# Stencil tail: every Y1/Y2 group gets its own buffer and load semaphore, the ACT gating order moves earlier, and the second add for group 1 goes from the Pool queue to the Vector engine

A Trainium2 kernel in raw Bass, reviewed for correctness before it was run.

## The reference

~~~python
import numpy as np
import jax
import jax.numpy as jnp
def _softmax(x, axis=-1):
    return jax.nn.softmax(x, axis=axis)
def _gelu(x):
    return jax.nn.gelu(x, approximate=True)
def _silu(x):
    return jax.nn.silu(x)
def _sigmoid(x):
    return jax.nn.sigmoid(x)
def _layernorm(x, axis=-1, eps=1e-05):
    m = jnp.mean(x, axis=axis, keepdims=True)
    v = jnp.var(x, axis=axis, keepdims=True)
    return (x - m) / jnp.sqrt(v + eps)
def _scatter_add(tgt, idx, src, axis=0):
    return tgt.at[idx].add(src)
def _segment_sum(src, seg, n):
    return jax.ops.segment_sum(src, seg, n)
kernel_name = 'mk_cond_seq_d2_seqx_r4_0108dc'
def setup_inputs(seed: int=0):
    np.random.seed(seed)
    _w = jnp.asarray
    def _rec_inputs():
        import jax
        import jax.numpy as jnp
        _rk = jax.random.key(seed)
        x = -0.0002928 + 1 * jax.random.normal(jax.random.fold_in(_rk, 1), (8, 256, 256), jnp.float32)
        _lenS = 256 - jax.random.randint(jax.random.fold_in(_rk, 7), (8,), 0, max(1, 256 // 4) + 1, jnp.int32)
        _lenS2 = 256 - jax.random.randint(jax.random.fold_in(_rk, 8), (8,), 0, max(1, 256 // 4) + 1, jnp.int32)
        itok_B_6_14 = jax.random.randint(jax.random.fold_in(_rk, 11), (8,), 6, 15, jnp.int32)
        condB_dt = jax.random.uniform(jax.random.fold_in(_rk, 12), (8,), jnp.float32, 0.0, 0.981965)
        return (x, itok_B_6_14, condB_dt)
    x, itok_B_6_14, condB_dt = _rec_inputs()
    def _L0_cond_setup():
        import jax, jax.numpy as jnp
        import numpy as np
        D = 256
        E = 8
        FF = 1024
        TOPK = 2
        S = 32
        SE = 64
        SH = 128
        B, T = (2, 512)
        def _forward(x, subject_ids, ln_g, ln_b, subj_emb, hyp_w1, hyp_b1, hyp_w2, hyp_b2, sty_w1, sty_b1, sty_w2, sty_b2, router_w, exp_w1, exp_b1, exp_w2, exp_b2):
            mu = x.mean(-1, keepdims=True)
            var = x.var(-1, keepdims=True)
            h = (x - mu) * jax.lax.rsqrt(var + 1e-05) * ln_g + ln_b
            m_t = h.mean(1, keepdims=True)
            v_t = h.var(1, keepdims=True)
            h_norm = (h - m_t) * jax.lax.rsqrt(v_t + 1e-08)
            se = subj_emb[subject_ids]
            hyp = jax.nn.relu(se @ hyp_w1 + hyp_b1) @ hyp_w2 + hyp_b2
            sty = jax.nn.relu(hyp @ sty_w1 + sty_b1) @ sty_w2 + sty_b2
            gamma, beta = jnp.split(sty, 2, axis=-1)
            gamma = jax.nn.softplus(gamma) + 1e-08
            h = h_norm * gamma[:, None, :] + beta[:, None, :]
            h_flat = h.reshape(-1, D)
            probs = jax.nn.softmax(h_flat @ router_w, axis=-1)
            gates, idx = jax.lax.top_k(probs, TOPK)
            gates = gates / gates.sum(-1, keepdims=True)
            N = h_flat.shape[0]
            combine = jnp.zeros((N, E), h_flat.dtype).at[jnp.arange(N)[:, None], idx].add(gates)
            hid = jax.nn.relu(jnp.einsum('nd,edf->nef', h_flat, exp_w1) + exp_b1)
            eout = jnp.einsum('nef,efd->ned', hid, exp_w2) + exp_b2
            y = jnp.einsum('ned,ne->nd', eout, combine)
            return x + y.reshape(x.shape)
        key = jax.random.key(seed)
        ks = jax.random.split(key, 16)
        n = lambda k, sh, s=0.02: jax.random.normal(k, sh, dtype=jnp.float32) * s
        return {'x': jax.random.normal(ks[0], (B, T, D), dtype=jnp.float32), 'subject_ids': jax.random.randint(ks[1], (B,), 0, S), 'ln_g': jnp.ones((D,), jnp.float32), 'ln_b': jnp.zeros((D,), jnp.float32), 'subj_emb': n(ks[2], (S, SE)), 'hyp_w1': n(ks[3], (SE, SH), 1.0 / np.sqrt(SE)), 'hyp_b1': jnp.zeros((SH,), jnp.float32), 'hyp_w2': n(ks[4], (SH, SH), 1.0 / np.sqrt(SH)), 'hyp_b2': jnp.zeros((SH,), jnp.float32), 'sty_w1': n(ks[5], (SH, SH // 2), 1.0 / np.sqrt(SH)), 'sty_b1': jnp.zeros((SH // 2,), jnp.float32), 'sty_w2': n(ks[6], (SH // 2, 2 * D), 1.0 / np.sqrt(SH // 2)), 'sty_b2': jnp.zeros((2 * D,), jnp.float32), 'router_w': n(ks[7], (D, E), 1.0 / np.sqrt(D)), 'exp_w1': n(ks[8], (E, D, FF), 1.0 / np.sqrt(D)), 'exp_b1': jnp.zeros((E, FF), jnp.float32), 'exp_w2': n(ks[9], (E, FF, D), 1.0 / np.sqrt(FF)), 'exp_b2': jnp.zeros((E, D), jnp.float32)}
    _L0_cond_all = _L0_cond_setup()
    _L0_cond_in = {k: v for k, v in _L0_cond_all.items() if k in ('ln_g', 'ln_b', 'subj_emb', 'hyp_w1', 'hyp_b1', 'hyp_w2', 'hyp_b2', 'sty_w1', 'sty_b1', 'sty_w2', 'sty_b2', 'router_w', 'exp_w1', 'exp_b1', 'exp_w2', 'exp_b2')}
    del _L0_cond_all
    def _L1_cond_setup():
        import jax, jax.numpy as jnp
        import numpy as np
        B, NX, NY = (16, 256, 256)
        def _grad(f, axis):
            fm = jnp.moveaxis(f, axis, -1)
            g = (jnp.roll(fm, -1, -1) - jnp.roll(fm, 1, -1)) * 0.5
            g0 = (-3.0 * fm[..., 0] + 4.0 * fm[..., 1] - fm[..., 2]) * 0.5
            gN = (3.0 * fm[..., -1] - 4.0 * fm[..., -2] + fm[..., -3]) * 0.5
            g = g.at[..., 0].set(g0).at[..., -1].set(gN)
            return jnp.moveaxis(g, -1, axis)
        def _grad2(f, axis):
            fm = jnp.moveaxis(f, axis, -1)
            g = jnp.roll(fm, -1, -1) - 2.0 * fm + jnp.roll(fm, 1, -1)
            g0 = 2.0 * fm[..., 0] - 5.0 * fm[..., 1] + 4.0 * fm[..., 2] - fm[..., 3]
            gN = 2.0 * fm[..., -1] - 5.0 * fm[..., -2] + 4.0 * fm[..., -3] - fm[..., -4]
            g = g.at[..., 0].set(g0).at[..., -1].set(gN)
            return jnp.moveaxis(g, -1, axis)
        key = jax.random.key(seed)
        k1, k2, k3, k4 = jax.random.split(key, 4)
        f = jax.random.uniform(k1, (B, NX, NY), dtype=jnp.float32)
        A_grid = jax.random.normal(k2, (2, NX, NY), dtype=jnp.float32)
        B_grid = jax.random.uniform(k3, (3, NX, NY), dtype=jnp.float32)
        dt = jax.random.uniform(k4, (B,), dtype=jnp.float32)
        return {'f': f, 'A_grid': A_grid, 'B_grid': B_grid, 'dt': dt}
    _L1_cond_all = _L1_cond_setup()
    _L1_cond_in = {k: v for k, v in _L1_cond_all.items() if k in ('A_grid', 'B_grid')}
    del _L1_cond_all
    return {'x': x, 'itok_B_6_14': itok_B_6_14, 'condB_dt': condB_dt, 'L0_cond_ln_g': _L0_cond_in['ln_g'], 'L0_cond_ln_b': _L0_cond_in['ln_b'], 'L0_cond_subj_emb': _L0_cond_in['subj_emb'], 'L0_cond_hyp_w1': _L0_cond_in['hyp_w1'], 'L0_cond_hyp_b1': _L0_cond_in['hyp_b1'], 'L0_cond_hyp_w2': _L0_cond_in['hyp_w2'], 'L0_cond_hyp_b2': _L0_cond_in['hyp_b2'], 'L0_cond_sty_w1': _L0_cond_in['sty_w1'], 'L0_cond_sty_b1': _L0_cond_in['sty_b1'], 'L0_cond_sty_w2': _L0_cond_in['sty_w2'], 'L0_cond_sty_b2': _L0_cond_in['sty_b2'], 'L0_cond_router_w': _L0_cond_in['router_w'], 'L0_cond_exp_w1': _L0_cond_in['exp_w1'], 'L0_cond_exp_b1': _L0_cond_in['exp_b1'], 'L0_cond_exp_w2': _L0_cond_in['exp_w2'], 'L0_cond_exp_b2': _L0_cond_in['exp_b2'], 'L1_cond_A_grid': _L1_cond_in['A_grid'], 'L1_cond_B_grid': _L1_cond_in['B_grid']}
def reference(x, itok_B_6_14, condB_dt, L0_cond_ln_g, L0_cond_ln_b, L0_cond_subj_emb, L0_cond_hyp_w1, L0_cond_hyp_b1, L0_cond_hyp_w2, L0_cond_hyp_b2, L0_cond_sty_w1, L0_cond_sty_b1, L0_cond_sty_w2, L0_cond_sty_b2, L0_cond_router_w, L0_cond_exp_w1, L0_cond_exp_b1, L0_cond_exp_w2, L0_cond_exp_b2, L1_cond_A_grid, L1_cond_B_grid):
    import jax
    import jax.numpy as jnp
    def _L0_cond_ref(x, subject_ids, ln_g, ln_b, subj_emb, hyp_w1, hyp_b1, hyp_w2, hyp_b2, sty_w1, sty_b1, sty_w2, sty_b2, router_w, exp_w1, exp_b1, exp_w2, exp_b2):
        import jax, jax.numpy as jnp
        import numpy as np
        D = 256
        E = 8
        FF = 1024
        TOPK = 2
        S = 32
        SE = 64
        SH = 128
        B, T = (2, 512)
        def _forward(x, subject_ids, ln_g, ln_b, subj_emb, hyp_w1, hyp_b1, hyp_w2, hyp_b2, sty_w1, sty_b1, sty_w2, sty_b2, router_w, exp_w1, exp_b1, exp_w2, exp_b2):
            mu = x.mean(-1, keepdims=True)
            var = x.var(-1, keepdims=True)
            h = (x - mu) * jax.lax.rsqrt(var + 1e-05) * ln_g + ln_b
            m_t = h.mean(1, keepdims=True)
            v_t = h.var(1, keepdims=True)
            h_norm = (h - m_t) * jax.lax.rsqrt(v_t + 1e-08)
            se = subj_emb[subject_ids]
            hyp = jax.nn.relu(se @ hyp_w1 + hyp_b1) @ hyp_w2 + hyp_b2
            sty = jax.nn.relu(hyp @ sty_w1 + sty_b1) @ sty_w2 + sty_b2
            gamma, beta = jnp.split(sty, 2, axis=-1)
            gamma = jax.nn.softplus(gamma) + 1e-08
            h = h_norm * gamma[:, None, :] + beta[:, None, :]
            h_flat = h.reshape(-1, D)
            probs = jax.nn.softmax(h_flat @ router_w, axis=-1)
            gates, idx = jax.lax.top_k(probs, TOPK)
            gates = gates / gates.sum(-1, keepdims=True)
            N = h_flat.shape[0]
            combine = jnp.zeros((N, E), h_flat.dtype).at[jnp.arange(N)[:, None], idx].add(gates)
            hid = jax.nn.relu(jnp.einsum('nd,edf->nef', h_flat, exp_w1) + exp_b1)
            eout = jnp.einsum('nef,efd->ned', hid, exp_w2) + exp_b2
            y = jnp.einsum('ned,ne->nd', eout, combine)
            return x + y.reshape(x.shape)
        return _forward(x, subject_ids, ln_g, ln_b, subj_emb, hyp_w1, hyp_b1, hyp_w2, hyp_b2, sty_w1, sty_b1, sty_w2, sty_b2, router_w, exp_w1, exp_b1, exp_w2, exp_b2)
    def _L1_cond_ref(f, A_grid, B_grid, dt):
        import jax, jax.numpy as jnp
        import numpy as np
        B, NX, NY = (16, 256, 256)
        def _grad(f, axis):
            fm = jnp.moveaxis(f, axis, -1)
            g = (jnp.roll(fm, -1, -1) - jnp.roll(fm, 1, -1)) * 0.5
            g0 = (-3.0 * fm[..., 0] + 4.0 * fm[..., 1] - fm[..., 2]) * 0.5
            gN = (3.0 * fm[..., -1] - 4.0 * fm[..., -2] + fm[..., -3]) * 0.5
            g = g.at[..., 0].set(g0).at[..., -1].set(gN)
            return jnp.moveaxis(g, -1, axis)
        def _grad2(f, axis):
            fm = jnp.moveaxis(f, axis, -1)
            g = jnp.roll(fm, -1, -1) - 2.0 * fm + jnp.roll(fm, 1, -1)
            g0 = 2.0 * fm[..., 0] - 5.0 * fm[..., 1] + 4.0 * fm[..., 2] - fm[..., 3]
            gN = 2.0 * fm[..., -1] - 5.0 * fm[..., -2] + 4.0 * fm[..., -3] - fm[..., -4]
            g = g.at[..., 0].set(g0).at[..., -1].set(gN)
            return jnp.moveaxis(g, -1, axis)
        Af = A_grid[None] * f[:, None]
        Bf = B_grid[None] * f[:, None]
        gradv_Af = _grad(Af[:, 0], 1) + _grad(Af[:, 1], 2)
        gradvv_Bf = _grad2(Bf[:, 0], 1) + _grad2(Bf[:, 1], 2) + _grad(_grad(Bf[:, 2], 2), 1) + _grad(_grad(Bf[:, 2], 1), 2)
        df = -gradv_Af + gradvv_Bf * 0.5
        f_new = f + df * dt[:, None, None]
        return jnp.maximum(f_new, 0.0)
    x = _L0_cond_ref(x, itok_B_6_14, L0_cond_ln_g, L0_cond_ln_b, L0_cond_subj_emb, L0_cond_hyp_w1, L0_cond_hyp_b1, L0_cond_hyp_w2, L0_cond_hyp_b2, L0_cond_sty_w1, L0_cond_sty_b1, L0_cond_sty_w2, L0_cond_sty_b2, L0_cond_router_w, L0_cond_exp_w1, L0_cond_exp_b1, L0_cond_exp_w2, L0_cond_exp_b2)
    x = _L1_cond_ref(x, L1_cond_A_grid, L1_cond_B_grid, condB_dt)
    return x
_drawn_inputs = setup_inputs
def setup_inputs(seed=0):
    import zlib
    import numpy as np
    out = dict(_drawn_inputs(seed))
    spreads = {'L0_cond_ln_g': (1.0, 0.2),
     'L0_cond_ln_b': (0.0, 0.1),
     'L0_cond_hyp_b1': (0.0, 0.1),
     'L0_cond_hyp_b2': (0.0, 0.1),
     'L0_cond_sty_b1': (0.0, 0.1),
     'L0_cond_sty_b2': (0.0, 0.1),
     'L0_cond_exp_b1': (0.0, 0.1),
     'L0_cond_exp_b2': (0.0, 0.1)}
    factors = {}
    for name, (base, spread) in spreads.items():
        noise = np.random.default_rng([zlib.crc32(name.encode()), seed]).standard_normal(out[name].shape)
        drawn = base * np.exp(spread * noise) if base else spread * noise
        out[name] = jnp.asarray(drawn.astype(out[name].dtype))
    for name, factor in factors.items():
        out[name] = (out[name] * factor).astype(out[name].dtype)
    return out
~~~

## The kernel before

This version passed the check below.

Parts that the change does not touch are left out, as marked.

~~~python
from contextlib import ExitStack
import numpy as np
import concourse.bass as bass
from concourse import mybir
ALU = mybir.AluOpType
ACT = mybir.ActivationFunctionType
F32 = mybir.dt.float32
F32R = mybir.dt.float32r
BF16 = mybir.dt.bfloat16
I32 = mybir.dt.int32
AX_X = mybir.AxisListType.X
P = 128
NB, T, D = 8, 256, 256
N = NB * T
NJ = N // P
KD = D // P
E, FF, TOPK = 8, 1024, 2
S_SUB, SE, SH = 32, 64, 128
FB = FF // P
ST = 256
TB = ST // P
ROWS = N * TOPK // P
NC = ROWS + E - 1
PAIRS, SINGLES = ROWS // TB, E - 1
NS = PAIRS + SINGLES
BANKS = FB // 2
EMPTY = 8192.0
C_IDENT = 0
C_PART = C_IDENT + P
C_BEFORE = C_PART + 2
C_EXPERT = C_BEFORE + P
C_SLOT = C_EXPERT + NJ * E
C_FRONT = C_SLOT + 2 * NS * E
C_D1 = C_FRONT
C_D2 = C_D1 + KD * T
C_EDGE = C_D2 + KD * T
C_ALL = C_EDGE + 24
# ... lines 38 to 53 left out
def constants():
# ... lines 55 to 58 left out
    c[:, C_EXPERT:C_EXPERT + NJ * E] = np.tile(np.arange(E), NJ)
# ... lines 60 to 73 left out
SMALL = {}
# ... lines 75 to 79 left out
SMALL_ALL = sum(v[1] for v in SMALL.values())
B1_ALL = E * FB
def pack(inputs):
# ... lines 83 to 85 left out
    for name, (rows, cols, at) in SMALL.items():
        a = np.asarray(inputs["L0_cond_" + name])
        if name == "router_w":
            a = a.reshape(KD, P, E).transpose(1, 0, 2)
        elif a.ndim == 1 and cols > 1:
            a = a.reshape(cols, P).T
        out[:rows, at:at + cols] = a.reshape(rows, cols)
    return out
def moe_then_stencil(nc, x, ids, dt, exp_w1, exp_b1, exp_w2, exp_b2, a_grid, b_grid, small, consts, out):
    h_rows = nc.dram_tensor("h_rows", (N, D), F32, kind="Internal").ap()
    y_rows = nc.dram_tensor("y_rows", (TOPK * N, D), F32, kind="Internal").ap()
    ctx = ExitStack()
    with ctx:
        def sb(name, shape, dt_=F32):
            return ctx.enter_context(nc.sbuf_tensor(name, shape, dt_))
        def sem(name):
            return ctx.enter_context(nc.semaphore(name))
        psum = ctx.enter_context(nc.psum_tensor("psum", [P, 8, 512], F32))
# ... lines 104 to 121 left out
        with ExitStack() as phase:
            def own(name, shape, dt_=F32):
                return phase.enter_context(nc.sbuf_tensor(name, shape, dt_))
# ... lines 125 to 137 left out
        with ExitStack() as phase:
            def own(name, shape, dt_=F32):
                return phase.enter_context(nc.sbuf_tensor(name, shape, dt_))
# ... lines 141 to 181 left out
            eq = own("eq", [P, NJ, E])
            cand = own("cand", [P, NJ, E])
            least = own("least", [P, NJ])
            oh = own("oh", [P, TOPK, NJ, E])
            lg2 = own("lg2", [P, NJ, E])
            gap = own("gap", [P, NJ])
            e2 = own("e2", [P, NJ])
            den = own("den", [P, NJ])
            m_bf = own("m_bf", [P, NJ, E], BF16)
            cnt_i = own("cnt_i", [P, E], I32)
            tl_i = own("tl_i", [P, 2, E], I32)
            tl_f = own("tl_f", [P, 2, E])
            t_end = own("t_end", [P, 2, E])
            t_off = own("t_off", [P, 2, E])
            base = own("base", [P, E])
            room = own("room", [P, E])
            jump = own("jump", [P, E])
            late = own("late", [P, NJ, E])
            pos = own("pos", [P, NJ, E])
            pick = own("pick", [P, TOPK, NJ, E])
            slot_f = own("slot_f", [P, TOPK * NJ])
            slot_i = own("slot_i", [P, TOPK * NJ], I32)
            low_i = own("low_i", [P, TOPK * NJ], I32)
            col_i = own("col_i", [P, TOPK * NJ], I32)
            low_f = own("low_f", [P, TOPK * NJ], BF16)
            col_f = own("col_f", [P, TOPK * NJ], BF16)
            row_of = own("row_of", [P, P, TOPK * NJ], BF16)
            col_of = own("col_of", [P, NC, TOPK * NJ], BF16)
            tile_of = own("tile_of", [P, TOPK * NJ], BF16)
            e_cmp = own("e_cmp", [1, 2, NS, E])
            e_sum = own("e_sum", [1, NS])
            num_i = own("num_i", [P, NC], I32)
            num_f = own("num_f", [P, NC])
        def part(name):
            rows, cols, at = SMALL[name]
            return small_sb[0:rows, at:at + cols]
        rw_sb = part("router_w").rearrange("p (k e) -> p k e", k=KD)
        emb, hw1, hw2, sw1, sw2 = (part(n) for n in ("subj_emb", "hyp_w1", "hyp_w2", "sty_w1", "sty_w2"))
        hb1, hb2, sbi1, sbi2 = (part(n) for n in ("hyp_b1", "hyp_b2", "sty_b1", "sty_b2"))
        ln_gain, ln_offset = part("ln_g"), part("ln_b")
        with ExitStack() as phase:
            def own(name, shape, dt_=F32):
                return phase.enter_context(nc.sbuf_tensor(name, shape, dt_))
            Y1, Y2, F0, FV, FD, GG, GF, PA, PB, CC, U1, U2, PP, PQ, SM, OUT = (
                [own(f"{n}_{par}", [P, 4 * D])[:, :] for par in range(2)]
                for n in ("t_y1", "t_y2", "t_f0", "t_f", "t_fd", "t_keep", "t_kept", "t_a0f", "t_b2f", "t_d1b2f",
                          "t_u1", "t_b0f", "t_pf", "t_qf", "t_cols", "t_out"))
            edge_p = own("edge_p", [P, 2, 2, 4, 2, 4])
        x_in = [sem(f"x_in{i}") for i in range(4)]
        ident_in, cst_in = sem("ident_in"), sem("cst_in")
        sty_in = sem("sty_in")
        exp_in = sem("exp_in")
        grid_in = sem("grid_in")
        chain = sem("chain")
        half_set = sem("half_set")
        var1_ok = sem("var1_ok")
        rs1_ok = sem("rs1_ok")
        z_ok = sem("z_ok")
        fwd_t = sem("fwd_t")
        pre_ok = sem("pre_ok")
        var2_ok = sem("var2_ok")
        rs2_ok = sem("rs2_ok")
        aff_ok, ht_ok = sem("aff_ok"), sem("ht_ok")
        eye_ok, iota_ok = sem("eye_ok"), sem("iota_ok")
        back_t = sem("back_t")
        htok_ok, htok_late = sem("htok_ok"), sem("htok_late")
        hrows_out = sem("hrows_out")
        sty_pe = sem("sty_pe")
        sty_act = sem("sty_act")
        sty_dve = sem("sty_dve")
        gap_ok = sem("gap_ok")
        e2_ok = sem("e2_ok")
        m_ok = sem("m_ok")
        rank_ok = sem("rank_ok")
        ohcol_ok = sem("ohcol_ok")
        tok0_ok, tok_ok = sem("tok0_ok"), sem("tok_ok")
        ohrow_ok = sem("ohrow_ok")
        perm_mm = sem("perm_mm")
        e_ok = sem("e_ok")
        w1_in = [sem(f"w1_in{i}") for i in range(2)]
        w2_in = [sem(f"w2_in{i}") for i in range(2)]
        w1_hi, w1_lo, w2_hi, w2_lo = sem("w1_hi"), sem("w1_lo"), sem("w2_hi"), sem("w2_lo")
        h_hi, h_lo = sem("h_hi"), sem("h_lo")
        b1_ok = sem("b1_ok")
        l1_done, relu_ok, hid_hi, hid_lo, l2_done = (sem("l1_done"), sem("relu_ok"), sem("hid_hi"),
                                                     sem("hid_lo"), sem("l2_done"))
        pool_go = sem("pool_go")
        tr_done, y_ok = sem("tr_done"), sem("y_ok")
        l2_half, y_half = sem("l2_half"), sem("y_half")
        src_ok, dst_ok = sem("src_ok"), sem("dst_ok")
        rows_in = [sem(f"rows_in{i}") for i in range(2)]
        y_out = [sem(f"y_out{i}") for i in range(2)]
        y_in = [[sem(f"y{c}_in{i}") for i in range(2)] for c in range(TOPK)]
        y_first = [[sem(f"y{c}_first{i}") for i in range(2)] for c in range(TOPK)]
        t_first = sem("t_first")
        t_f, t_u2 = sem("t_f"), sem("t_u2")
        t_u1, t_s, t_gf, t_mm, t_relu = (sem(n) for n in ("t_u1", "t_s", "t_gf", "t_mm", "t_relu"))
        y1_added, y2_added = sem("y1_added"), sem("y2_added")
        t_keep, t_fd, t_gated = sem("t_keep"), sem("t_fd"), sem("t_gated")
        out_dma = [sem(f"out_dma{i}") for i in range(3)]
        grids_ok = sem("grids_ok")
        x_tok = x.rearrange("b (q p) d -> p (b q) d", p=P)
        out_tok = out.rearrange("b (q p) d -> p (b q) d", p=P)
        h_rows_tok = h_rows.rearrange("(j p) d -> p j d", p=P)
        y_rows_tok = y_rows.rearrange("(c j p) d -> c p j d", c=TOPK, p=P)
        w1_of = exp_w1.rearrange("e (k p) f -> p e k f", p=P)
        w2_of = exp_w2.rearrange("e (b p) d -> p e b d", b=FB)
        block = ctx.enter_context(nc.Block())
        NPAIR = NB // 2
        def field(g):
            return FV[0] if g == 0 else x_sb[:, 4 * g:4 * g + 4, :].rearrange("p j d -> p (j d)")
        TURNS = 6
        FIRST, ROUNDS = 4, 3
        assert NS == FIRST + TURNS * ROUNDS + 1
        def at_slot(k, m):
            return k if m is None else TURNS * m + (k - TURNS)
        def landed(k, m):
            return 16 * (k // 2 + 1) if m is None else 8 * TURNS * m + 16 * (k // 2 + 1) - 8 * TURNS
        def moved(k, m):
            per = 16 * cols_of_parity(TURNS - 1)
            return 16 * cols_of_parity(k) if m is None else per * m + 16 * cols_of_parity(k) - per
        def column(k, m):
            per = first_col(k + TURNS) - first_col(k)
            return first_col(k) if m is None else per * m + first_col(k) - per
        STYLE = 5
        CHUNK = 8
        LATE = NB // 2
        def rows_taken(b):
            return (htok_ok, b + 1) if b < LATE else (htok_late, b + 1 - LATE)
        @block.sync
        def _(sp):
            for i in range(4):
                sp.dma_start(x_sb[:, 4 * i:4 * i + 4, :], x_tok[:, 4 * i:4 * i + 4, :]).then_inc(x_in[i], 16)
                if i == 0:
                    sp.dma_start(small_sb[:, :], small[:, 0:SMALL_ALL]).then_inc(sty_in, 16)
            def load(dst, src, s):
# ... lines 318 to 325 left out
                sp.wait_ge(*rows_taken(b))
                for j in range(2 * b, 2 * b + 2):
                    sp.dma_start(h_rows_tok[:, j, :].rearrange("p (k n) -> p k n", k=KD),
                                 h_tok[:, j, :, 0:P]).then_inc(hrows_out, 16)
            def weights(k, m):
                s, par = at_slot(k, m), k % 2
                e = sp.value_load(e_idx[0:1, bass.DynSlice(s, 1)], min_val=0, max_val=E - 1)
                sp.wait_ge(w1_hi, s - 1)
                sp.wait_ge(w1_lo, s - 1)
                sp.dma_start(w1_raw[par].rearrange("p (k f) -> p k f", k=KD),
                             w1_of[:, bass.DynSlice(e, 1), :, :].rearrange("p e k f -> p (e k) f")
                             ).then_inc(w1_in[par], 16)
                sp.wait_ge(w2_hi, s - 1)
                sp.wait_ge(w2_lo, s - 1)
                sp.dma_start(w2_raw[par].rearrange("p (b d) -> p b d", b=FB),
                             w2_of[:, bass.DynSlice(e, 1), :, :].rearrange("p e b d -> p (e b) d")
                             ).then_inc(w2_in[par], 16)
            sp.wait_ge(e_ok, 1)
            sp.wait_ge(back_t, NB)
            first_e = [sp.value_load(e_idx[0:1, s:s + 1], min_val=0, max_val=E - 1) for s in range(2)]
            for s in range(2):
                sp.dma_start(w1_raw[s].rearrange("p (k f) -> p k f", k=KD),
                             w1_of[:, bass.DynSlice(first_e[s], 1), :, :].rearrange("p e k f -> p (e k) f")
                             ).then_inc(w1_in[s], 16)
            sp.wait_ge(rows_in[0], moved(0, None))
            for s in range(2):
                sp.dma_start(w2_raw[s].rearrange("p (b d) -> p b d", b=FB),
                             w2_of[:, bass.DynSlice(first_e[s], 1), :, :].rearrange("p e b d -> p (e b) d")
                             ).then_inc(w2_in[s], 16)
            for k in range(2, FIRST):
                weights(k, None)
            with sp.Fori(1, ROUNDS + 1) as m:
                for k in range(FIRST, FIRST + TURNS):
                    weights(k, m)
            weights(NS - 1, None)
            sp.wait_ge(l2_done, NS)
            for par in range(2):
                sp.wait_ge(y_out[par], 16 * cols_of_parity(NS - 1 - par))
            for i in range(2):
                for c, buf in enumerate((Y1, Y2)):
                    sp.dma_start(buf[0][:, 2 * D * i:2 * D * i + 2 * D].rearrange("p (j d) -> p j d", j=2),
                                 y_rows_tok[c, :, 2 * i:2 * i + 2, :]).then_inc(y_first[c][i], 16)
            for g in range(1, NPAIR):
                if g == 2:
                    sp.wait_ge(t_f, 1)
                elif g > 2:
                    sp.wait_ge(y2_added, 16 * (g - 2))
                for c, buf in enumerate((Y1, Y2)):
                    sp.dma_start(buf[g % 2].rearrange("p (j d) -> p j d", j=4),
                                 y_rows_tok[c, :, 4 * g:4 * g + 4, :]).then_inc(y_in[c][g % 2], 16)
            for g in range(NPAIR - 1):
                sp.wait_ge(t_relu, g + 1)
                sp.dma_start(out_tok[:, 4 * g:4 * g + 4, :],
                             OUT[g % 2].rearrange("p (j d) -> p j d", j=4)).then_inc(out_dma[g % 2], 16)
            g = NPAIR - 1
            for q in range(2):
                sp.wait_ge(t_relu, NPAIR + q)
                sp.dma_start(out_tok[:, 4 * g + q:4 * g + 4:2, :],
                             OUT[g % 2].rearrange("p (i q d) -> p q i d", i=2, q=2)[:, q]).then_inc(out_dma[2], 16)
            sp.wait_ge(out_dma[0], 16 * (NPAIR // 2))
            sp.wait_ge(out_dma[1], 16 * (NPAIR // 2 - 1))
            sp.wait_ge(out_dma[2], 32)
            sp.wait_ge(hrows_out, 16 * NJ)
        @block.scalar
        def _(act):
            def load(dst, src, s):
                act.dma_start(dst, src).then_inc(s, 16)
            load(id_i[:, :], ids.rearrange("(a b) -> a b", a=1).partition_broadcast(S_SUB), sty_in)
            load(cst[:, 0:C_BEFORE], consts[:, 0:C_BEFORE], ident_in)
            load(cst[:, C_BEFORE:C_FRONT], consts[:, C_BEFORE:C_FRONT], cst_in)
            act.wait_ge(half_set, 1)
            act.activation(warm[:, :], half[:, :], ACT.Copy)
            def style(i):
                act.wait_ge(sty_pe, i + 1)
                if i == 0:
                    last = act.activation(se_t[:, :], banks[1][0:SE, 0:NB], ACT.Copy)
                elif i == 1:
                    last = act.activation(hy1[:, :], banks[1][:, 8:8 + NB], ACT.Relu, bias=hb1[:, 0:1])
                elif i == 2:
                    last = act.activation(hy2[:, :], banks[1][:, 16:16 + NB], ACT.Identity, bias=hb2[:, 0:1])
                elif i == 3:
                    last = act.activation(sy1[:, :], banks[1][0:SH // 2, 24:24 + NB], ACT.Relu, bias=sbi1[:, 0:1])
                else:
                    for c in range(4):
                        last = act.activation(sty[:, c, :], banks[1][:, 32 + 8 * c:40 + 8 * c], ACT.Identity,
                                              bias=sbi2[:, c:c + 1])
                last.then_inc(sty_act, 1)
            def front(b):
                act.wait_ge(fwd_t, b + 1)
                for k in range(KD):
                    last = act.activation(h_pre[:, k, T * b:T * b + T], banks[4 + b % 2][:, T * k:T * k + T],
                                          ACT.Identity, bias=ln_offset[:, k:k + 1], scale=ln_gain[:, k:k + 1])
                last.then_inc(pre_ok, 1)
# ... lines 419 to 490 left out
            def step(k, m, last_slot=False):
# ... lines 492 to 496 left out
                if k == 0:
                    split_w2(k, m)
                elif not last_slot:
                    split_w1(k + 1, m)
                act.wait_ge(b1_ok, s + 1)
                relus(k, m, 0)
                relus(k, m, 1)
                high(k, m, 0)
                relus(k, m, 2)
                high(k, m, 1)
                relus(k, m, 3)
                if not last_slot:
                    split_h(k + 1, m)
                high(k, m, 2)
                high(k, m, 3)
                if k > 0:
                    split_w2(k, m)
            act.wait_ge(exp_in, 32)
            act.wait_ge(e_ok, 1)
            split_w1(0, None, first=True)
            split_w1(1, None, first=True)
            split_h(0, None)
            for k in range(FIRST):
                step(k, None)
            with act.Fori(1, ROUNDS + 1) as m:
                for k in range(FIRST, FIRST + TURNS):
                    step(k, m)
            step(NS - 1, None, last_slot=True)
            def relu_out(g):
                act.wait_ge(t_mm, g + 1)
                if g >= 2:
                    act.wait_ge(out_dma[g % 2], 16 * (g // 2))
                act.activation(OUT[g % 2].rearrange("p (i q d) -> p q i d", i=2, q=2),
                               psum[:, 2 * g:2 * g + 2, :].rearrange("p q (i d) -> p q i d", i=2),
                               ACT.Relu).then_inc(t_relu, 1)
            act.wait_ge(grids_ok, 1)
            act.wait_ge(l2_done, NS)
            act.wait_ge(y_ok, NS)
            def keep(g):
                if g >= 2:
                    act.wait_ge(t_gf, g - 1)
                for i in range(2):
                    last = act.activation(GG[g % 2][:, 512 * i:512 * i + 512],
                                          grid[:, 3, :, :].rearrange("p q d -> p (q d)"), ACT.Identity,
                                          bias=ones8[:, 0:1], scale=dt_n[:, 2 * g + i:2 * g + i + 1])
                last.then_inc(t_keep, 1)
            def gated(g):
                for c, y in enumerate((Y1, Y2)):
                    act.wait_ge(y_in[c][g % 2], 16 * ((g + 1) // 2))
                    for j in range(4):
                        yj = y[g % 2][:, D * j:D * j + D]
                        last = act.activation(yj, yj, ACT.Copy, scale=gates[:, c, 4 * g + j:4 * g + j + 1])
                    last.then_inc(t_gated, 1)
            keep(0)
            for g in range(NPAIR):
                if g >= 2:
                    act.wait_ge(t_s, g - 1)
                    act.wait_ge(t_u2, g - 1)
                for i in range(2):
                    if g == 0 and i == 0:
                        act.wait_ge(t_first, 1)
                    elif g == 0:
                        act.wait_ge(t_f, 1)
                    else:
                        act.wait_ge(y2_added, 16 * g)
                    last = act.activation(FD[g % 2][:, 512 * i:512 * i + 512], field(g)[:, 512 * i:512 * i + 512],
                                          ACT.Copy, scale=dt_b[:, 2 * g + i:2 * g + i + 1])
                last.then_inc(t_fd, 1)
                if g < NPAIR - 1:
                    keep(g + 1)
                    gated(g + 1)
                if g >= 1:
                    relu_out(g - 1)
            for q in range(2):
                act.wait_ge(t_mm, NPAIR + q)
                if q == 0:
                    act.wait_ge(out_dma[(NPAIR - 1) % 2], 16 * ((NPAIR - 1) // 2))
                act.activation(OUT[(NPAIR - 1) % 2].rearrange("p (i q d) -> p q i d", i=2, q=2)[:, q],
                               banks[2 * NPAIR - 2 + q].rearrange("p (i d) -> p i d", i=2),
                               ACT.Relu).then_inc(t_relu, 1)
        @block.gpsimd
        def _(pool):
            pool.memset(half[:, :], -0.5).then_inc(half_set, 1)
            pool.wait_ge(half_set, 1)
            def number(out, pattern):
                pool.iota(out, pattern=pattern, base=0, channel_multiplier=0,
                          allow_small_or_imprecise_dtypes=True).then_inc(iota_ok, 1)
            for i in range(NB + 3):
                if i < NB:
                    pool.wait_ge(var1_ok, i + 1)
                    pool.tensor_tensor(rs1[:, 2 * i:2 * i + 2], var1[:, 2 * i:2 * i + 2], half[:, 0:2],
                                       ALU.pow).then_inc(rs1_ok, 1)
                if i >= 3:
                    pool.wait_ge(var2_ok, i - 2)
                    pool.tensor_tensor(rs2[:, i - 3, :], var2[:, i - 3, :], half[:, 0:KD],
                                       ALU.pow).then_inc(rs2_ok, 1)
            number(tile_of[:, :], [[P, TOPK * NJ]])
            number(col_of[:, :, :], [[1, NC], [0, TOPK * NJ]])
            number(row_of[:, :, :], [[1, P], [0, TOPK * NJ]])
            def gather(k, m):
                s, par = at_slot(k, m), k % 2
                pool.wait_ge(src_ok, s + 1)
                if k >= 2:
                    pool.wait_ge(tr_done, s - 1)
                pool.sem_inc(pool_go, 1)
                for t in range(width(k)):
                    pool.indirect_dma_start(
                        out=gathered[:, par, t, :], out_offset=None, in_=h_rows,
                        in_offset=bass.IndirectOffsetOnAxis(ap=src_cur[:, par, t:t + 1], axis=0),
                    ).then_inc(rows_in[par], 16)
            def scatter(k, m, halves=False):
                s, par = at_slot(k, m), k % 2
                pool.wait_ge(y_half if halves else y_ok, 1 if halves else s + 1)
                pool.wait_ge(dst_ok, s + 1)
                pool.sem_inc(pool_go, 1)
                for t in range(width(k)):
                    if halves and t == 1:
                        pool.wait_ge(y_ok, s + 1)
                    pool.indirect_dma_start(
                        out=y_rows, out_offset=bass.IndirectOffsetOnAxis(ap=dst_cur[:, par, t:t + 1], axis=0),
                        in_=y_sb[:, par, t, :], in_offset=None, bounds_check=TOPK * N - 1, oob_is_err=False,
                    ).then_inc(y_out[par], 16)
            pool.wait_ge(hrows_out, 16 * NJ)
            for k in range(FIRST):
                gather(k, None)
            for k in range(2, FIRST):
                gather(k + 2, None)
                scatter(k - 2, None)
            with pool.Fori(1, ROUNDS + 1) as m:
                for k in range(FIRST, FIRST + TURNS):
                    gather(k + 2, m)
                    scatter(k - 2, m)
            scatter(NS - 3, None)
            scatter(NS - 2, None)
            scatter(NS - 1, None, halves=True)
            for g in range(1, NPAIR):
                pool.wait_ge(t_gated, 2 * g - 1)
                pool.dma_start(field(g), Y1[g % 2], accum_op=ALU.add).then_inc(y1_added, 16)
                pool.wait_ge(t_gated, 2 * g)
                pool.wait_ge(y1_added, 16 * g)
                pool.dma_start(field(g), Y2[g % 2], accum_op=ALU.add).then_inc(y2_added, 16)
        @block.tensor
        def _(pe):
            def style(i):
                if i == 0:
                    pe.wait_ge(sty_in, 32)
                    pe.wait_ge(sty_dve, 1)
                    last = pe.matmul(banks[1][0:SE, 0:NB], emb[:, :], oh_s[:, :], start=True, stop=True)
                else:
                    pe.wait_ge(sty_act, i)
                if i == 1:
                    last = pe.matmul(banks[1][:, 8:8 + NB], hw1[:, :], se_t[:, :], start=True, stop=True)
                elif i == 2:
                    last = pe.matmul(banks[1][:, 16:16 + NB], hw2[:, :], hy1[:, :], start=True, stop=True)
                elif i == 3:
                    last = pe.matmul(banks[1][0:SH // 2, 24:24 + NB], sw1[:, :], hy2[:, :], start=True, stop=True)
                elif i == 4:
                    for c in range(4):
                        last = pe.matmul(banks[1][:, 32 + 8 * c:40 + 8 * c], sw2[:, P * c:P * c + P], sy1[:, :],
                                         start=True, stop=True)
                last.then_inc(sty_pe, 1)
            pe.wait_ge(ident_in, 16)
            def forward(b):
                pe.wait_ge(z_ok, b + 1)
                if b >= 2:
                    pe.wait_ge(pre_ok, b - 1)
                for k in range(KD):
                    for q in range(2):
                        last = pe.transpose(banks[4 + b % 2][:, T * k + P * q:T * k + P * q + P],
                                            z[:, (2 * b + q) % 4, P * k:P * k + P], ident)
                last.then_inc(fwd_t, 1)
            def back(b):
                pe.wait_ge(ht_ok, b + 1)
                if b >= 2:
                    pe.wait_ge(*rows_taken(b - 2))
                for q in range(2):
                    for k in range(KD):
                        at = (P + E) * k
                        last = pe.matmul(banks[(6 if b % 2 == 0 else 2) + q][:, at:at + P + E],
                                         hT[:, k, T * b + P * q:T * b + P * q + P], eye_rw[:, k, :],
                                         start=True, stop=True)
                last.then_inc(back_t, 1)
            for i in range(NB + 3):
                if i < NB:
# ... lines 681 to 718 left out
            PARTS = ((0, 0), (0, 1), (1, 0))
# ... lines 720 to 779 left out
            def along_rows(g, col, u, start=False):
                for q in range(2):
                    for k in range(2):
                        at = col + T * k + P * q
                        rows_mm(g, q, cst[:, at:at + P], u[g % 2], k, start=start and k == 0)
            for g in range(NPAIR + 1):
                if g >= 1:
                    pe.wait_ge(t_s, g)
                    for q in range(2):
                        last = rows_mm(g - 1, q, ident, SM[(g - 1) % 2], q, stop=True)
                        if g == NPAIR or q == 1:
                            last.then_inc(t_mm, 1)
                if g < NPAIR:
                    pe.wait_ge(t_gf, g + 1)
                    for q in range(2):
                        rows_mm(g, q, ident, GF[g % 2], q, start=True)
                    pe.wait_ge(t_u2, g + 1)
                    along_rows(g, C_D2, U2)
                    pe.wait_ge(t_u1, g + 1)
                    along_rows(g, C_D1, U1)
        @block.vector
        def _(dve):
# ... lines 802 to 944 left out
            TC = TOPK * NJ
# ... lines 946 to 1037 left out
            with dve.Fori(1, ROUNDS + 1) as m:
                for k in range(FIRST, FIRST + TURNS):
                    dve_step(k, m)
            dve.wait_ge(grid_in, 64)
            A0, A1, B0, B1, B2 = (grid[:, n, :, :].rearrange("p q d -> p (q d)") for n in range(5))
            dve.tensor_scalar(dt_n[:, :], dt_b[:, :], -1.0, None, ALU.mult)
            dve.tensor_tensor(gr[:, 0, :], B1, A1, ALU.subtract)
            dve.tensor_tensor(gr[:, 1, :], B1, A1, ALU.add)
            ew = cst[:, C_EDGE:C_EDGE + 24].rearrange("p (n c) -> p n c", n=3)
            for at, cols in ((slice(0, 4), slice(0, 4)), (slice(4, 8), slice(D - 4, D))):
                for n, gi, dst in ((0, 3, edge_w[:, 0, 0:KD, at]), (1, 1, edge_t[:, :, at]),
                                   (2, 4, edge_w[:, 1, 0:KD, at])):
                    last = dve.tensor_tensor(dst, grid[:, gi, :, cols], ew[:, n:n + 1, at].broadcast_to([P, KD, 4]),
                                             ALU.mult)
            link(last)
            link(dve.tensor_tensor(edge_w[:, 0, 0:KD, :], edge_w[:, 0, 0:KD, :], edge_t[:, :, :], ALU.add))
            dve.tensor_copy(edge_w[:, :, KD:2 * KD, :], edge_w[:, :, 0:KD, :])
            dve.tensor_scalar(gr[:, 2, :], B2, 0.5, None, ALU.mult)
            dve.tensor_scalar(gr[:, 0:2, :], gr[:, 0:2, :], 0.5, None, ALU.mult).then_inc(grids_ok, 1)
            finish(NS - 3, None)
            for bank in range(BANKS):
                low_hid(NS - 1, None, bank)
            low_w2(NS - 1, None)
            finish(NS - 2, None)
            finish(NS - 1, None, halves=True)
            dve.wait_ge(grids_ok, 1)
            def edge_cols(v):
                ends = v.rearrange("p r (s c) -> p r s c", c=4)
                return ends[:, :, 0:D // 4:D // 4 - 1, :]
            def add_up():
                for i in range(2):
                    for c, y, dst in ((0, Y1, F0), (1, Y2, FV)):
                        dve.wait_ge(y_first[c][i], 16)
                        for j in range(2 * i, 2 * i + 2):
                            at = slice(D * j, D * j + D)
                            last = dve.scalar_tensor_tensor(
                                out=dst[0][:, at], in0=y[0][:, at], scalar=gates[:, c, j:j + 1],
                                in1=x_sb[:, j, :] if c == 0 else F0[0][:, at], op0=ALU.mult, op1=ALU.add)
                        if c == 0:
                            link(last)
                    if i == 0:
                        last.then_inc(t_first, 1)
                last.then_inc(t_f, 1)
            def wide(v):
                return v.rearrange("p (i n) -> p i n", i=2)
            def over(v):
                return v.rearrange("p (a n) -> p a n", a=1).broadcast_to([P, 2, 512])
            def rows_of(v):
                return v.rearrange("p (r d) -> p r d", d=D)
            def center(g):
                par = g % 2
                if g == 0:
                    dve.wait_ge(t_f, 1)
                else:
                    dve.wait_ge(y2_added, 16 * g)
                dve.wait_ge(t_keep, g + 1)
                if g >= 2:
                    dve.wait_ge(t_mm, g - 1)
                dve.tensor_tensor(GF[par], GG[par], field(g), ALU.mult).then_inc(t_gf, 1)
            def products(g):
                par = g % 2
                f, a, b = FD[par], PA[par], PB[par]
                dve.wait_ge(t_fd, g + 1)
                dve.tensor_tensor(wide(b), over(gr[:, 2, :]), wide(f), ALU.mult)
                for kind in range(2):
                    last = dve.tensor_tensor(edge_p[:, par, kind, :, :, :], edge_cols(rows_of(f)),
                                             edge_w[:, kind, :, :].rearrange("p r (s c) -> p r s c", s=2), ALU.mult)
                link(last)
                dve.tensor_tensor(wide(U2[par]), over(B0), wide(f), ALU.mult).then_inc(t_u2, 1)
                bv, cv = rows_of(b), rows_of(CC[par])
                dve.tensor_reduce(cv[:, :, 0:D:D - 1], edge_p[:, par, 1, :, :, :], AX_X, ALU.add)
                dve.tensor_reduce(rows_of(SM[par])[:, :, 0:D:D - 1], edge_p[:, par, 0, :, :, :], AX_X, ALU.add)
                dve.tensor_tensor(cv[:, :, 1:D - 1], bv[:, :, 2:D], bv[:, :, 0:D - 2], ALU.subtract)
                link(dve.tensor_tensor(wide(a), over(A0), wide(f), ALU.mult))
                dve.tensor_tensor(U1[par], CC[par], a, ALU.subtract).then_inc(t_u1, 1)
                dve.tensor_tensor(wide(PP[par]), over(gr[:, 0, :]), wide(f), ALU.mult)
                link(dve.tensor_tensor(wide(PQ[par]), over(gr[:, 1, :]), wide(f), ALU.mult))
            def along_columns(g):
                par = g % 2
                pv, qv = rows_of(PP[par]), rows_of(PQ[par])
                dve.tensor_tensor(rows_of(SM[par])[:, :, 1:D - 1], pv[:, :, 2:D], qv[:, :, 0:D - 2],
                                  ALU.add).then_inc(t_s, 1)
            add_up()
            for g in range(NPAIR):
                center(g)
                products(g)
                along_columns(g)
_INS = ['x', 'itok_B_6_14', 'condB_dt', 'L0_cond_exp_w1', 'L0_cond_exp_b1', 'L0_cond_exp_w2', 'L0_cond_exp_b2',
        'L1_cond_A_grid', 'L1_cond_B_grid']
def kernel(**inputs):
    import concourse.bacc as _bacc
    from concourse.bass_utils import run_bass_kernel_spmd as _run
    nc = _bacc.Bacc("TRN2", target_bir_lowering=False, num_devices=1)
    arrays, args = {}, []
    given = {name: np.ascontiguousarray(inputs[name]) for name in _INS}
    for name, a in {**given, "small": pack(inputs), "constants": constants()}.items():
        arrays[f"in_{name}_dram"] = a
        args.append(nc.dram_tensor(f"in_{name}_dram", a.shape, mybir.dt.from_np(a.dtype), kind="ExternalInput").ap())
    args.append(nc.dram_tensor("out_0_dram", (NB, T, D), F32, kind="ExternalOutput").ap())
    moe_then_stencil(nc, *args)
    r = _run(nc, [arrays], core_ids=[0])
    return r.results[0]["out_0_dram"]
~~~

## The change

The tail combines the two gated expert rows with the residual and then runs the stencil in four groups of four row tiles. Giving each group its own `Y1`/`Y2` buffer and `y_in` semaphore lets SP issue all loads at once, without waiting for earlier groups to be consumed. ACT can then gate groups two ahead. For group 1 the second accumulate DMA is replaced by a Vector add, so that its fixed DMA latency leaves the critical path between group 0 and group 1.

~~~diff
--- before.py
+++ after.py
@@ -221,11 +221,13 @@
         ln_gain, ln_offset = part("ln_g"), part("ln_b")
         with ExitStack() as phase:
             def own(name, shape, dt_=F32):
                 return phase.enter_context(nc.sbuf_tensor(name, shape, dt_))
-            Y1, Y2, F0, FV, FD, GG, GF, PA, PB, CC, U1, U2, PP, PQ, SM, OUT = (
+            Y1, Y2 = ([own(f"{n}_{g}", [P, 4 * D])[:, :] for g in range(NB // 2)] for n in ("t_y1", "t_y2"))
+            F0, FV = ([own(f"{n}_0", [P, 4 * D])[:, :]] for n in ("t_f0", "t_f"))
+            FD, GG, GF, PA, PB, CC, U1, U2, PP, PQ, SM, OUT = (
                 [own(f"{n}_{par}", [P, 4 * D])[:, :] for par in range(2)]
-                for n in ("t_y1", "t_y2", "t_f0", "t_f", "t_fd", "t_keep", "t_kept", "t_a0f", "t_b2f", "t_d1b2f",
+                for n in ("t_fd", "t_keep", "t_kept", "t_a0f", "t_b2f", "t_d1b2f",
                           "t_u1", "t_b0f", "t_pf", "t_qf", "t_cols", "t_out"))
             edge_p = own("edge_p", [P, 2, 2, 4, 2, 4])
         x_in = [sem(f"x_in{i}") for i in range(4)]
         ident_in, cst_in = sem("ident_in"), sem("cst_in")
@@ -270,9 +272,9 @@
         l2_half, y_half = sem("l2_half"), sem("y_half")
         src_ok, dst_ok = sem("src_ok"), sem("dst_ok")
         rows_in = [sem(f"rows_in{i}") for i in range(2)]
         y_out = [sem(f"y_out{i}") for i in range(2)]
-        y_in = [[sem(f"y{c}_in{i}") for i in range(2)] for c in range(TOPK)]
+        y_in = [[sem(f"y{c}_in{g}") for g in range(NB // 2)] for c in range(TOPK)]
         y_first = [[sem(f"y{c}_first{i}") for i in range(2)] for c in range(TOPK)]
         t_first = sem("t_first")
         t_f, t_u2 = sem("t_f"), sem("t_u2")
         t_u1, t_s, t_gf, t_mm, t_relu = (sem(n) for n in ("t_u1", "t_s", "t_gf", "t_mm", "t_relu"))
@@ -365,15 +367,11 @@
                 for c, buf in enumerate((Y1, Y2)):
                     sp.dma_start(buf[0][:, 2 * D * i:2 * D * i + 2 * D].rearrange("p (j d) -> p j d", j=2),
                                  y_rows_tok[c, :, 2 * i:2 * i + 2, :]).then_inc(y_first[c][i], 16)
             for g in range(1, NPAIR):
-                if g == 2:
-                    sp.wait_ge(t_f, 1)
-                elif g > 2:
-                    sp.wait_ge(y2_added, 16 * (g - 2))
                 for c, buf in enumerate((Y1, Y2)):
-                    sp.dma_start(buf[g % 2].rearrange("p (j d) -> p j d", j=4),
-                                 y_rows_tok[c, :, 4 * g:4 * g + 4, :]).then_inc(y_in[c][g % 2], 16)
+                    sp.dma_start(buf[g].rearrange("p (j d) -> p j d", j=4),
+                                 y_rows_tok[c, :, 4 * g:4 * g + 4, :]).then_inc(y_in[c][g], 16)
             for g in range(NPAIR - 1):
                 sp.wait_ge(t_relu, g + 1)
                 sp.dma_start(out_tok[:, 4 * g:4 * g + 4, :],
                              OUT[g % 2].rearrange("p (j d) -> p j d", j=4)).then_inc(out_dma[g % 2], 16)
@@ -541,11 +539,11 @@
                                           bias=ones8[:, 0:1], scale=dt_n[:, 2 * g + i:2 * g + i + 1])
                 last.then_inc(t_keep, 1)
             def gated(g):
                 for c, y in enumerate((Y1, Y2)):
-                    act.wait_ge(y_in[c][g % 2], 16 * ((g + 1) // 2))
+                    act.wait_ge(y_in[c][g], 16)
                     for j in range(4):
-                        yj = y[g % 2][:, D * j:D * j + D]
+                        yj = y[g][:, D * j:D * j + D]
                         last = act.activation(yj, yj, ACT.Copy, scale=gates[:, c, 4 * g + j:4 * g + j + 1])
                     last.then_inc(t_gated, 1)
             keep(0)
             for g in range(NPAIR):
@@ -554,20 +552,23 @@
                     act.wait_ge(t_u2, g - 1)
                 for i in range(2):
                     if g == 0 and i == 0:
                         act.wait_ge(t_first, 1)
-                    elif g == 0:
-                        act.wait_ge(t_f, 1)
+                    elif g < 2:
+                        act.wait_ge(t_f, g + 1)
                     else:
-                        act.wait_ge(y2_added, 16 * g)
+                        act.wait_ge(y2_added, 16 * (g - 1))
                     last = act.activation(FD[g % 2][:, 512 * i:512 * i + 512], field(g)[:, 512 * i:512 * i + 512],
                                           ACT.Copy, scale=dt_b[:, 2 * g + i:2 * g + i + 1])
                 last.then_inc(t_fd, 1)
+                if g == 0:
+                    gated(1)
                 if g < NPAIR - 1:
                     keep(g + 1)
-                    gated(g + 1)
                 if g >= 1:
                     relu_out(g - 1)
+                if g < NPAIR - 2:
+                    gated(g + 2)
             for q in range(2):
                 act.wait_ge(t_mm, NPAIR + q)
                 if q == 0:
                     act.wait_ge(out_dma[(NPAIR - 1) % 2], 16 * ((NPAIR - 1) // 2))
@@ -630,12 +631,13 @@
             scatter(NS - 2, None)
             scatter(NS - 1, None, halves=True)
             for g in range(1, NPAIR):
                 pool.wait_ge(t_gated, 2 * g - 1)
-                pool.dma_start(field(g), Y1[g % 2], accum_op=ALU.add).then_inc(y1_added, 16)
-                pool.wait_ge(t_gated, 2 * g)
-                pool.wait_ge(y1_added, 16 * g)
-                pool.dma_start(field(g), Y2[g % 2], accum_op=ALU.add).then_inc(y2_added, 16)
+                pool.dma_start(field(g), Y1[g], accum_op=ALU.add).then_inc(y1_added, 16)
+                if g >= 2:
+                    pool.wait_ge(t_gated, 2 * g)
+                    pool.wait_ge(y1_added, 16 * g)
+                    pool.dma_start(field(g), Y2[g], accum_op=ALU.add).then_inc(y2_added, 16)
         @block.tensor
         def _(pe):
             def style(i):
                 if i == 0:
@@ -1077,20 +1079,24 @@
                             link(last)
                     if i == 0:
                         last.then_inc(t_first, 1)
                 last.then_inc(t_f, 1)
+            def add_second():
+                dve.wait_ge(t_gated, 2)
+                dve.wait_ge(y1_added, 16)
+                dve.tensor_tensor(field(1), field(1), Y2[1], ALU.add).then_inc(t_f, 1)
             def wide(v):
                 return v.rearrange("p (i n) -> p i n", i=2)
             def over(v):
                 return v.rearrange("p (a n) -> p a n", a=1).broadcast_to([P, 2, 512])
             def rows_of(v):
                 return v.rearrange("p (r d) -> p r d", d=D)
             def center(g):
                 par = g % 2
-                if g == 0:
-                    dve.wait_ge(t_f, 1)
+                if g < 2:
+                    dve.wait_ge(t_f, g + 1)
                 else:
-                    dve.wait_ge(y2_added, 16 * g)
+                    dve.wait_ge(y2_added, 16 * (g - 1))
                 dve.wait_ge(t_keep, g + 1)
                 if g >= 2:
                     dve.wait_ge(t_mm, g - 1)
                 dve.tensor_tensor(GF[par], GG[par], field(g), ALU.mult).then_inc(t_gf, 1)
@@ -1121,8 +1127,10 @@
             for g in range(NPAIR):
                 center(g)
                 products(g)
                 along_columns(g)
+                if g == 0:
+                    add_second()
 _INS = ['x', 'itok_B_6_14', 'condB_dt', 'L0_cond_exp_w1', 'L0_cond_exp_b1', 'L0_cond_exp_w2', 'L0_cond_exp_b2',
         'L1_cond_A_grid', 'L1_cond_B_grid']
 def kernel(**inputs):
     import concourse.bacc as _bacc
~~~

## The check

The check is the build for the chip, then a run in the instruction-level simulator with its race detector on. The run must end, and the outputs must be finite and agree with the reference within bounds. The ways it can end:

A. it passes
B. a data race: two accesses to the same memory (SBUF, PSUM or DRAM) that nothing orders, a PSUM bank conflict among them
C. a semaphore race: a wait that different increments can meet, or an increment or clear that is not ordered with a wait and can change what the wait sees
D. deadlock or hang: instructions wait on each other for ever, whether the build finds the cycle, the simulator stops, or the run times out
E. NaN or inf turns up in an output or on the way
F. wrong values: finite, but they differ from the reference by more than the check allows
G. a read of memory that was never written or still holds another tile's data, or an access out of bounds
H. the build refuses the kernel: no space, an operand or instruction that the hardware rules do not allow, or a check of the builder such as low-precision accumulation
I. the chip stops the program with an error

## The review, before the run

**Space and aliasing.** The tail phase held 16 × 2 × 4 KiB = 128 KiB. It now holds 8 × 4 (Y) + 2 × 4 (F0, FV) + 24 × 4 = 136 KiB, plus `edge_p`. With about 50 KiB of persistent tensors estimated from the visible shapes, this should fit in roughly 208 KiB.

The shift moves `GG[0]` from offset 40 KiB to 48 KiB of the overlaid phase. `keep(0)` is the only early writer. It waits for `grids_ok`, `l2_done >= NS` and `y_ok >= NS`, but not for the last scatter to finish reading `y_sb`. An overlap there would be a data race; the allocation is not shown, and that offset probably lies in weight buffers. Every Y load still follows both `y_out` waits, so the extra loads are as safe as the old one for group 1.

**Y loads.** Each `y_in[c][g]` with g >= 1 gets exactly one DMA and is waited on with 16. Buffers are never reused, so dropping the SP waits is sound. The total is about 95 semaphores, under the 256 on the core, of which some are reserved.

**Deadlock.** `t_f` reaches 1 in `add_up` and 2 in `add_second`.
- ACT at g=0 runs FD(0), gated(1), keep(1), gated(2), and none of these needs `t_f` at 2.
- `add_second` needs `t_gated` 2 and `y1_added` 16, both available by then.
- FD(1) and `center(1)` take `t_f` 2.
- FD(2) and FD(3) take `y2_added` 16 and 32, which the Pool adds for g=2 and g=3 supply.
- `relu_out` and `keep` keep their earlier waits. There is no cycle.

**Values.** `gates[:, c, 4*g+j]` is unchanged. `add_second` has matching `[P, 1024]` operands in fp32 and runs in place element by element. `Y2[1]` is covered by `t_gated >= 2`.

**`y1_added`.** This is the place that deserves the least trust. Before, Pool waited on `y1_added >= 16*g` after each Y1 add, so only one DMA incrementing that semaphore was ever in flight. Now, for g=1, that wait sits under `if g >= 2:`. Pool issues the add of `Y1[1]`, goes to g=2, waits only for `t_gated >= 3`, and issues the add of `Y1[2]` with `.then_inc(y1_added, 16)`.

`t_gated` 3 comes from gated(2), which ACT now runs in trip g=0. It depends on `y_in[0][2]` and ACT program order, not on `add_second` or on completion of the first add. Both DMAs can therefore be in flight together on one semaphore.

`dve.wait_ge(y1_added, 16)` means "the `Y1[1]` add has landed". The Trainium skill's page "DMA: Bandwidth & Descriptors" says the 16 is made of separate increments from SDMA engines that finish independently. It warns that two in-flight DMAs sharing a semaphore can meet a wait before the first has landed. For example, 10 increments from the first add and 6 from the second give 16. The Vector engine would then read and write `field(1)` while the first accumulate is still modifying it. Sharing a queue does not order completion.

**`y2_added`.** Here too a wait asks for less than the full total. The add of `Y2[2]` is followed, with no wait on `y2_added`, by the adds of `Y1[3]` and `Y2[3]`. `t_gated` 5 and 6 come from gated(3), now in trip g=1, before ACT's wait for `y2_added >= 16`. Before the `Y2[3]` add Pool waits for `y1_added >= 48`, which needs the `Y1[3]` add, issued after the `Y2[2]` add. In the old order, gated(g) followed FD(g-1), which waited on `y2_added`.

Pool's own waits for 32 and 48 are sound, since they count every add issued so far. Elsewhere the shown code gives concurrent DMAs separate semaphores (`x_in`, `y_first`) or waits for the full total (`hrows_out`, `out_dma[2]`), which suggests the checker holds to this rule. The simulated timing may well complete the adds in order, so a value error is unlikely to appear first.

Chances: A 17%, B 9%, C 65%, D 1%, E 1%, F 2%, G 1%, H 3%, I 1%.

Forecast: C

## The result

The version failed with a semaphore race.

~~~text
SemaphoreRace: DVE (I-3931) waits for semaphore $186 y1_added >= 16, which can be met by Pool (I-1444) (incremented it to 16) and also by Pool (I-1446) (incremented it to 32): on hardware the wait may pass after either.
~~~

## The repair

A later version passed the same check. Against the failing version:

~~~diff
--- before.py
+++ after.py
@@ -272,19 +272,20 @@
         l2_half, y_half = sem("l2_half"), sem("y_half")
         src_ok, dst_ok = sem("src_ok"), sem("dst_ok")
         rows_in = [sem(f"rows_in{i}") for i in range(2)]
         y_out = [sem(f"y_out{i}") for i in range(2)]
         y_in = [[sem(f"y{c}_in{g}") for g in range(NB // 2)] for c in range(TOPK)]
         y_first = [[sem(f"y{c}_first{i}") for i in range(2)] for c in range(TOPK)]
         t_first = sem("t_first")
         t_f, t_u2 = sem("t_f"), sem("t_u2")
         t_u1, t_s, t_gf, t_mm, t_relu = (sem(n) for n in ("t_u1", "t_s", "t_gf", "t_mm", "t_relu"))
-        y1_added, y2_added = sem("y1_added"), sem("y2_added")
+        y1_added = [sem(f"y1_added{g}") for g in range(NB // 2)]
+        y2_added = [sem(f"y2_added{g}") for g in range(NB // 2)]
         t_keep, t_fd, t_gated = sem("t_keep"), sem("t_fd"), sem("t_gated")
         out_dma = [sem(f"out_dma{i}") for i in range(3)]
         grids_ok = sem("grids_ok")
         x_tok = x.rearrange("b (q p) d -> p (b q) d", p=P)
         out_tok = out.rearrange("b (q p) d -> p (b q) d", p=P)
         h_rows_tok = h_rows.rearrange("(j p) d -> p j d", p=P)
         y_rows_tok = y_rows.rearrange("(c j p) d -> c p j d", c=TOPK, p=P)
         w1_of = exp_w1.rearrange("e (k p) f -> p e k f", p=P)
         w2_of = exp_w2.rearrange("e (b p) d -> p e b d", b=FB)
@@ -550,19 +551,19 @@
                 if g >= 2:
                     act.wait_ge(t_s, g - 1)
                     act.wait_ge(t_u2, g - 1)
                 for i in range(2):
                     if g == 0 and i == 0:
                         act.wait_ge(t_first, 1)
                     elif g < 2:
                         act.wait_ge(t_f, g + 1)
                     else:
-                        act.wait_ge(y2_added, 16 * (g - 1))
+                        act.wait_ge(y2_added[g], 16)
                     last = act.activation(FD[g % 2][:, 512 * i:512 * i + 512], field(g)[:, 512 * i:512 * i + 512],
                                           ACT.Copy, scale=dt_b[:, 2 * g + i:2 * g + i + 1])
                 last.then_inc(t_fd, 1)
                 if g == 0:
                     gated(1)
                 if g < NPAIR - 1:
                     keep(g + 1)
                 if g >= 1:
                     relu_out(g - 1)
@@ -626,23 +627,23 @@
             with pool.Fori(1, ROUNDS + 1) as m:
                 for k in range(FIRST, FIRST + TURNS):
                     gather(k + 2, m)
                     scatter(k - 2, m)
             scatter(NS - 3, None)
             scatter(NS - 2, None)
             scatter(NS - 1, None, halves=True)
             for g in range(1, NPAIR):
                 pool.wait_ge(t_gated, 2 * g - 1)
-                pool.dma_start(field(g), Y1[g], accum_op=ALU.add).then_inc(y1_added, 16)
+                pool.dma_start(field(g), Y1[g], accum_op=ALU.add).then_inc(y1_added[g], 16)
                 if g >= 2:
                     pool.wait_ge(t_gated, 2 * g)
-                    pool.wait_ge(y1_added, 16 * g)
-                    pool.dma_start(field(g), Y2[g], accum_op=ALU.add).then_inc(y2_added, 16)
+                    pool.wait_ge(y1_added[g], 16)
+                    pool.dma_start(field(g), Y2[g], accum_op=ALU.add).then_inc(y2_added[g], 16)
         @block.tensor
         def _(pe):
             def style(i):
                 if i == 0:
                     pe.wait_ge(sty_in, 32)
                     pe.wait_ge(sty_dve, 1)
                     last = pe.matmul(banks[1][0:SE, 0:NB], emb[:, :], oh_s[:, :], start=True, stop=True)
                 else:
                     pe.wait_ge(sty_act, i)
@@ -1076,32 +1077,32 @@
                                 out=dst[0][:, at], in0=y[0][:, at], scalar=gates[:, c, j:j + 1],
                                 in1=x_sb[:, j, :] if c == 0 else F0[0][:, at], op0=ALU.mult, op1=ALU.add)
                         if c == 0:
                             link(last)
                     if i == 0:
                         last.then_inc(t_first, 1)
                 last.then_inc(t_f, 1)
             def add_second():
                 dve.wait_ge(t_gated, 2)
-                dve.wait_ge(y1_added, 16)
+                dve.wait_ge(y1_added[1], 16)
                 dve.tensor_tensor(field(1), field(1), Y2[1], ALU.add).then_inc(t_f, 1)
             def wide(v):
                 return v.rearrange("p (i n) -> p i n", i=2)
             def over(v):
                 return v.rearrange("p (a n) -> p a n", a=1).broadcast_to([P, 2, 512])
             def rows_of(v):
                 return v.rearrange("p (r d) -> p r d", d=D)
             def center(g):
                 par = g % 2
                 if g < 2:
                     dve.wait_ge(t_f, g + 1)
                 else:
-                    dve.wait_ge(y2_added, 16 * (g - 1))
+                    dve.wait_ge(y2_added[g], 16)
                 dve.wait_ge(t_keep, g + 1)
                 if g >= 2:
                     dve.wait_ge(t_mm, g - 1)
                 dve.tensor_tensor(GF[par], GG[par], field(g), ALU.mult).then_inc(t_gf, 1)
             def products(g):
                 par = g % 2
                 f, a, b = FD[par], PA[par], PB[par]
                 dve.wait_ge(t_fd, g + 1)
                 dve.tensor_tensor(wide(b), over(gr[:, 2, :]), wide(f), ALU.mult)
~~~

## Why

**The fault.** `y1_added` counts up to two DMAs in flight at once, and the Vector engine waits for the first alone.

Only the Pool's tail loop increments the semaphore, with `pool.dma_start(field(g), Y1[g], accum_op=ALU.add).then_inc(y1_added, 16)`, once for each g = 1, 2, 3. The totals are therefore 16, 32 and 48. By that count, I-1444 ("incremented it to 16") is the add of `Y1[1]`, and I-1446 ("incremented it to 32") is the add of `Y1[2]`. The wait is `dve.wait_ge(y1_added, 16)` in `add_second`, the only `y1_added` wait on the Vector engine.

**Why the second add is not held back.** Before the change, Pool ran `pool.wait_ge(y1_added, 16 * g)` in every trip, before that trip's `Y2` add. The `Y1` add of trip g+1 could thus not be issued until that of trip g had landed. The change puts this wait under `if g >= 2:`. Trip g=1 now issues one DMA and ends. Before its `Y1` add, trip g=2 needs only `pool.wait_ge(t_gated, 2 * g - 1)`, which asks for 3.

ACT supplies that 3 from `gated(2)`, which the new order runs in trip g=0 under `if g < NPAIR - 2:`. Nothing before it in that trip waits for the `Y1[1]` add or for `add_second`. Both adds can then be in flight, each delivering its 16 in separate parts. The value 16 may be the first add complete, or a mixture such as 10 + 6. The second case would let `dve.tensor_tensor(field(1), field(1), Y2[1], ALU.add)` run beside an unfinished accumulate into `field(1)`.

**The repair.** The lines that remove the reported race are `y1_added = [sem(f"y1_added{g}") for g in range(NB // 2)]`, the increment on `y1_added[g]`, and `dve.wait_ge(y1_added[1], 16)`. Only one DMA ever increments `y1_added[1]`, so 16 can mean only that the `Y1[1]` add has landed. This is a cure, because the wait now names the event it needs. Pool's `pool.wait_ge(y1_added[g], 16)` follows from the split; its old form, `16 * g`, already demanded every add issued so far.

The `y2_added` lines play no part in the printed message. In the failing version the `Y2[2]` add brings `y2_added` to 16 and the `Y2[3]` add to 32. ACT and the Vector engine wait for 16 at g=2. The `Y2[3]` add needs `t_gated` 6, from `gated(3)` in ACT's trip g=1, and `y1_added` 48. The 48 needs the `Y1[3]` add, which Pool issues after the `Y2[2]` add on the same queue. By the code that wait is not the same case.

The repair leaves the buffers, the ACT order and the move of group 1's second add to the Vector engine as they were. The repaired version passed, so those parts needed no correction for the check.

**Not settled.** The tool printed one race. Whether it would have objected to `y2_added` with only `y1_added` split is not run. Taking the Pool wait back out of the `if` would also put the `Y1` adds in order; that is not run, and it would leave `y2_added` untouched. Whether the simulated values were right is not shown.

## On a chip

The fault can occur there too, by the Trainium skill's page "DMA: Bandwidth & Descriptors": the 16 is made of increments from engines that finish independently, so a wait on a semaphore shared by two DMAs in flight can pass before the first has landed. The page also says that nothing holds the bytes between an accumulating DMA's read and its write, so the Vector add on `field(1)` could read old values or be overwritten. No chip run is shown.

## The review in hindsight

The review named the fault, the semaphore and the waiter, and chose the letter that came. The deciding step was to ask what now holds back the second increment: "for g=1, that wait sits under `if g >= 2:`". It followed this with the source of `t_gated` 3: "gated(2), which ACT now runs in trip g=0". Together these show that both adds can be in flight while the Vector engine waits for 16.

It also separated the sound waits from the unsound one: Pool's 32 and 48 count every add issued so far, and the Vector engine's 16 does not. The repair also changed the `y2_added` lines, which the tool did not print.

The doubt about `GG[0]` over `y_sb` stayed open for want of the allocation lines. The repaired version kept that layout and passed.

## What to carry to other kernels

When a wait is removed or made conditional, check whether it also kept a second DMA from starting on the same semaphore. For each wait on a DMA semaphore, list all DMAs on that semaphore that can be in flight together before the wait passes. If the wait asks for less than their full total, a mixture of their increments may meet it; the repair took this away with one semaphore per DMA in flight. Recheck this when another engine's work moves earlier, since its old order may have been what spaced the DMAs.
